# A change to a kernel

A Trainium2 kernel in Tile. Each change is traced through the code before it is run; then its result is given, and at the end why.

## The inputs

The reference program's inputs, by name, type and shape:

~~~text
x: float32 [2, 128, 64, 64]
L0_conv_ln1_w: float32 [128]
L0_conv_w_qkv: float32 [640, 128]
L0_conv_w_dw: float32 [640, 1, 3, 3]
L0_conv_temperature: float32 [4, 1, 1]
L0_conv_w_po: float32 [128, 128]
L0_conv_ln2_w: float32 [128]
L0_conv_w_proj: float32 [128, 128]
L0_conv_b_proj: float32 [128]
L1_conv_w2: float32 [128, 128, 1, 3]
L1_conv_p6w: float32 [1, 128, 7, 1]
L1_conv_w7: float32 [128, 1, 1, 5]
L1_conv_w8: float32 [128, 1, 5, 5]
L1_conv_p9w: float32 [1, 1, 7, 128]
L2_conv_kr_w: float32 [32, 32, 64, 33]
L2_conv_kr_x: float32 [32, 32, 64, 33]
L2_conv_kr_y: float32 [32, 32, 64, 33]
L2_conv_kr_z: float32 [32, 32, 64, 33]
L2_conv_ki_w: float32 [32, 32, 64, 33]
L2_conv_ki_x: float32 [32, 32, 64, 33]
L2_conv_ki_y: float32 [32, 32, 64, 33]
L2_conv_ki_z: float32 [32, 32, 64, 33]
L3_conv_wq: float32 [128, 128]
L3_conv_bq: float32 [128]
L3_conv_wk: float32 [128, 128]
L3_conv_bk: float32 [128]
L3_conv_wv: float32 [128, 128]
L3_conv_bv: float32 [128]
~~~

## The kernel

This version passes the check below. Parts that the changes do not touch are left out, as marked.

~~~python
import math
from contextlib import ExitStack
import numpy as np
import concourse.bass as bass
import concourse.tile as tile
from concourse import mybir
from concourse._compat import with_exitstack
F32 = mybir.dt.float32
AF = mybir.ActivationFunctionType
ALU = mybir.AluOpType
AX = mybir.AxisListType
PSUM = bass.MemoryType.PSUM
B, C, H, W = 2, 128, 64, 64
S = H * W
CH = 512
NCH = S // CH
ROWS = CH // W
NQT = S // 128
# ... lines 19 to 29 left out
    first = dict(k)
# ... lines 31 to 67 left out
    where, at, parts = {}, 0, []
    for name, a in blocks.items():
        full = np.zeros((128, a.shape[1]), np.float32)
# ... lines 71 to 86 left out
    for n, _ in enumerate(main):
        if n % every == every - 1:
            next(side, None)
    for _ in side:
        pass
def _group_stats(nc, pool, psum_tile, x, cst, eps_t):
    st = pool.tile([128, NCH, 6], F32, tag="gn_st", name="gn_st")
    for c in range(NCH):
        nc.vector.bn_stats(st[:, c, :], x[:, c * CH : (c + 1) * CH])
    mv = pool.tile([128, 2], F32, tag="gn_mv", name="gn_mv")
    nc.vector.bn_aggr(mv, st)
    pm = psum_tile()
    nc.tensor.matmul(pm[:, 0:1], cst["group"], mv[:, 0:1], start=True, stop=True)
    mean = pool.tile([128, 1], F32, tag="gn_mean", name="gn_mean")
    nc.vector.tensor_copy(mean, pm[:, 0:1])
    d = pool.tile([128, 1], F32, tag="gn_d", name="gn_d")
    nc.vector.tensor_sub(d, mv[:, 0:1], mean)
    e = pool.tile([128, 1], F32, tag="gn_e", name="gn_e")
    nc.vector.scalar_tensor_tensor(e, d, d, mv[:, 1:2], ALU.mult, ALU.add)
    pv = psum_tile()
    nc.tensor.matmul(pv[:, 0:1], cst["group"], e, start=True, stop=True)
    sd = pool.tile([128, 1], F32, tag="gn_sd", name="gn_sd")
    nc.scalar.activation(sd, pv[:, 0:1], AF.Sqrt, bias=eps_t)
    rstd = pool.tile([128, 1], F32, tag="gn_rstd", name="gn_rstd")
    nc.vector.reciprocal(rstd, sd)
    return mean, rstd
def _normalized(nc, out, x, mean, rstd):
    nc.vector.tensor_scalar(out, x, mean, rstd, ALU.subtract, ALU.mult)
# ... lines 115 to 123 left out
    pm = pool.tile([128, nh, NQT, NCH], F32, tag="max_part", name="max_part")
# ... lines 125 to 129 left out
                ps = ps_pool.tile([128, 2, CH], F32, tag="sp", name="ps_max")
# ... lines 131 to 143 left out
        pt = ps_pool.tile([128, 2, CH], F32, tag="sp", name="ps_maxt")
# ... lines 145 to 150 left out
def _attn_pass(nc, p_pool, ps_pool, acc_pool, blocks, q, k, values, hs, d, nh, done):
    waiting = []
    acc = [None]
    def multiply(qb, kt, p, w):
        if kt == 0 and p == 0:
            acc[0] = acc_pool.tile([128, CH], F32, tag="acc", name="ps_acc")
        for jj in range(2):
            r = hs * (p + jj)
            nc.tensor.matmul(
                acc[0][r : r + hs, :],
                values(kt, p + jj),
                w[:, jj, :],
                start=(kt == 0),
                stop=(kt == NQT - 1),
            )
        if kt == NQT - 1 and p + 2 == nh:
            done(qb, acc[0])
    for qb in range(NCH):
        qm = blocks[qb % len(blocks)]
        _own_rows(nc, qm, q, slice(qb * CH, (qb + 1) * CH), hs, d + 1, nh)
        for kt in range(NQT):
            for p in range(0, nh, 2):
                ps = ps_pool.tile([128, 2, CH], F32, tag="sp", name="ps_s")
# ... lines 174 to 183 left out
                waiting.append((qb, kt, p, w))
                if len(waiting) > 1:
                    multiply(*waiting.pop(0))
# ... lines 187 to 191 left out
def _layer0_general(ctx, tc, X, a, cst, eps5):
    nc = tc.nc
    HS, D, NH = 64, 32, 2
    one = ctx.enter_context(tc.tile_pool(name="l0_one", bufs=1))
    small = ctx.enter_context(tc.tile_pool(name="l0_small", bufs=2))
    spp = ctx.enter_context(tc.tile_pool(name="l0_sp", bufs=3, space=PSUM))
    accp = ctx.enter_context(tc.tile_pool(name="l0_acc", bufs=2, space=PSUM))
    def sp():
        return spp.tile([128, 2, CH], F32, tag="sp", name="ps_sp")
    def acc():
        return accp.tile([128, CH], F32, tag="acc", name="ps_acc")
    ident = cst["ident"]
    w_po = one.tile([128, 128], F32, name="w_po")
# ... lines 205 to 207 left out
    ln1 = _col(nc, one, a["L0_conv_ln1_w"], "ln1")
    ln2 = _col(nc, one, a["L0_conv_ln2_w"], "ln2")
    b_pr = _col(nc, one, a["L0_conv_b_proj"], "b_pr")
    temp = one.tile([128, 1], F32, name="temp")
# ... lines 212 to 215 left out
    wc = one.tile([128, 9, 5 * C], F32, name="wc")
    with tc.tile_pool(name="l0_w", bufs=2) as wp:
        w_qkv = wp.tile([128, 5 * C], F32, name="w_qkv", bufs=1)
        nc.sync.dma_start(w_qkv, a["L0_conv_w_qkv"])
        for t in range(9):
            w_dw = wp.tile([128, 5 * C], F32, name="w_dw")
# ... lines 222 to 225 left out
    vt = one.tile([128, NQT, 2, 3, 32], F32, name="vt")
# ... lines 227 to 233 left out
    def inverse_std(pool, y):
        pc = acc()
        nc.tensor.matmul(pc, cst["center"], y, start=True, stop=True)
        sq = pool.tile([128, CH], F32, tag="ch", name="sq")
        nc.scalar.activation(sq, pc, AF.Square)
        pv = acc()
        nc.tensor.matmul(pv, cst["mean"], sq, start=True, stop=True)
        sd = pool.tile([128, CH], F32, tag="ch", name="sd")
        nc.scalar.activation(sd, pv, AF.Sqrt, bias=eps5)
        r = pool.tile([128, CH], F32, tag="ch", name="r")
        nc.vector.reciprocal(r, sd)
        return r
    def convolved(xn, grp, c):
        ps = acc()
        out = ps.rearrange("p (h w) -> p h w", w=W)
        for t in range(9):
            nc.tensor.matmul(
                out,
                wc[:, t, grp * C : (grp + 1) * C],
                xn[:, c * ROWS + t // 3 : (c + 1) * ROWS + t // 3, t % 3 : t % 3 + W],
                start=(t == 0),
                stop=(t == 8),
            )
        return ps
    def top(t):
        return _max_pass(nc, small, spp, ident, max_blocks, qs[t], ks[t], HS, D, NH)
    def inverse_norm(pool, ss, name):
        n = pool.tile([128, 1], F32, tag=name, name=name)
        nc.vector.tensor_reduce(n, ss, AX.X, ALU.add)
        nc.scalar.activation(n, n, AF.Sqrt)
        nc.vector.tensor_scalar_max(n, n, 1e-12)
        nc.vector.reciprocal(n, n)
        return n
    for b in range(B):
        x = X[:, b, :]
        with tc.tile_pool(name="l0_xn", bufs=1) as xp, tc.tile_pool(name="l0_ch", bufs=5) as cp:
            mean, rstd = _group_stats(nc, small, acc, x, cst, eps5)
            xn = xp.tile([128, H + 2, W + 2], F32, name="xn")
# ... lines 272 to 276 left out
                g = cp.tile([128, CH], F32, tag="ch", name="g")
# ... lines 278 to 287 left out
            ss = small.tile([128, 4, NCH], F32, tag="ss", name="ss")
# ... lines 289 to 291 left out
                    junk = cp.tile([128, CH], F32, tag="ch", name="junk")
# ... lines 293 to 302 left out
            sc = small.tile([128, 1], F32, tag="sc", name="sc")
# ... lines 304 to 311 left out
            def channels_and_values():
                gram = sp()
                for c in range(NCH):
                    raw = cp.tile([128, 2, CH], F32, tag="ch2", name="raw", bufs=2)
                    for n, grp in ((0, 3), (1, 4)):
                        ps = convolved(xn, grp, c)
                        junk = cp.tile([128, CH], F32, tag="ch", name="junk")
# ... lines 319 to 321 left out
                    tok = cp.tile([128, 2, CH], F32, tag="ch2", name="tok", bufs=2)
# ... lines 323 to 343 left out
                g2 = small.tile([128, 128], F32, tag="g2", name="g2", bufs=1)
                nc.vector.tensor_scalar_mul(g2, gram[:, 0, :128], nk2)
                pt = sp()
# ... lines 347 to 358 left out
                a2 = small.tile([128, 128], F32, tag="a2", name="a2", bufs=1)
# ... lines 360 to 364 left out
                for c in range(NCH):
                    ps = convolved(xn, 2, c)
                    v = cp.tile([128, CH], F32, tag="ch", name="v")
                    nc.scalar.copy(v, ps)
                    yield
                    po = acc()
                    nc.tensor.matmul(po, a2, v, start=True, stop=True)
                    nc.scalar.copy(o[:, c * CH : (c + 1) * CH], po)
                    pt = sp()
# ... lines 374 to 384 left out
        with tc.tile_pool(name="l0_p", bufs=3) as pp, tc.tile_pool(name="l0_fin", bufs=5) as cp:
            q_blocks = _zero_blocks(nc, cp, 2, NH, CH, "q_block")
            def attend(t):
                def values(kt, j):
                    return vt[:, kt, t, j : j + 2, :].rearrange("p a d -> p (a d)")
                def done(qb, ac):
                    cols = slice(qb * CH, (qb + 1) * CH)
                    rec = cp.tile([128, CH], F32, tag="ch", name="rec")
# ... lines 393 to 396 left out
                    o1 = cp.tile([128, CH], F32, tag="ch", name="o1")
                    rows = slice(64 * t, 64 * t + 64)
# ... lines 399 to 411 left out
            for c in range(NCH):
                cols = slice(c * CH, (c + 1) * CH)
                ps = acc()
                nc.tensor.matmul(ps, w_po, o[:, cols], start=True, stop=True)
                y = cp.tile([128, CH], F32, tag="ch", name="y")
                nc.scalar.copy(y, ps)
                r = inverse_std(cp, y)
                yn = cp.tile([128, CH], F32, tag="ch", name="yn")
# ... lines 420 to 424 left out
def _layer1(ctx, tc, X, a, cst, eps5):
    nc = tc.nc
    one = ctx.enter_context(tc.tile_pool(name="l1_one", bufs=1))
    two = ctx.enter_context(tc.tile_pool(name="l1_two", bufs=2))
    psp = ctx.enter_context(tc.tile_pool(name="l1_ps", bufs=4, space=PSUM))
    pcp = ctx.enter_context(tc.tile_pool(name="l1_pc", bufs=1, space=PSUM))
    ident = cst["ident"]
    def bank():
        return psp.tile([128, CH], F32, tag="bank", name="ps_bank")
    w2 = one.tile([128, 3, C], F32, name="w2")
# ... lines 435 to 448 left out
    for b in range(B):
        x = X[:, b, :]
        xi = x.rearrange("p (h w) -> p h w", w=W)
        mean, rstd = _group_stats(nc, two, bank, x, cst, eps5)
# ... lines 453 to 463 left out
        for u in range(0, 32, 4):
# ... lines 465 to 467 left out
            pt = bank()
# ... lines 469 to 480 left out
        for c in range(NCH):
            ps = bank()
            pv = ps.rearrange("p (h w) -> p h w", w=W)
# ... lines 484 to 518 left out
        for c in range(NCH):
            ps = bank()
            pv = ps.rearrange("p (h w) -> p h w", w=W)
# ... lines 522 to 537 left out
            cols = slice(c * CH, (c + 1) * CH)
            nc.vector.tensor_add(x[:, cols], ps, x[:, cols])
@with_exitstack
def _layer2(ctx, tc, X, a, cst, src, eps5):
    nc = tc.nc
    one = ctx.enter_context(tc.tile_pool(name="l2_one", bufs=1))
    wpool = ctx.enter_context(tc.tile_pool(name="l2_w", bufs=3))
    two = ctx.enter_context(tc.tile_pool(name="l2_two", bufs=2))
    psp = ctx.enter_context(tc.tile_pool(name="l2_ps", bufs=2, space=PSUM))
    ident = cst["ident"]
# ... lines 548 to 551 left out
    for b in range(B):
        x = X[:, b, :]
        mean, rstd = _group_stats(nc, two, bank, x, cst, eps5)
        for w0 in range(0, W, 4):
# ... lines 556 to 559 left out
            pt = bank()
# ... lines 561 to 566 left out
            gt = two.tile([128, 256], F32, name="gt")
# ... lines 568 to 583 left out
    for f0 in range(0, H, FROWS):
# ... lines 585 to 599 left out
        for pair in range(0, FROWS, 2):
            e = two.tile([128, 2, FW, 4, B, 3], F32, name="e")
            for fl in range(2):
                fh = f0 + pair + fl
                m = min(fh, H - fh)
                for b in range(B):
                    pt = bank()
# ... lines 607 to 613 left out
                    yt = two.tile([128, CH], F32, name="yt")
# ... lines 615 to 647 left out
        for b in range(B):
            pt = bank()
# ... lines 650 to 660 left out
            pq = bank()
            for gq in range(FROWS):
                nc.tensor.matmul(
                    pq[:, gq * 128 : (gq + 1) * 128],
# ... lines 665 to 669 left out
            for gq in range(FROWS):
                fh = f0 + gq
                dst = z[:, b, :, :, min(fh, H - fh)].rearrange("p w c -> p c w")
                got = pq[:, gq * 128 : (gq + 1) * 128].rearrange("p (c w) -> p c w", c=2)
# ... lines 674 to 677 left out
    for b in range(B):
        xi = X[:, b, :].rearrange("p (h w) -> p h w", w=W)
        for w0 in range(0, W, 4):
            pt = bank()
            for i in range(4):
                nc.tensor.transpose(
                    pt[: 2 * FH, i * 128 : (i + 1) * 128],
                    z[:, b, w0 + i, :, :].rearrange("p c f -> p (c f)"),
                    ident,
                )
            zt = two.tile([2 * FH, 4, 128], F32, name="zt")
            nc.scalar.copy(zt.rearrange("p i c -> p (i c)"), pt[: 2 * FH, :])
            po = bank()
            for i in range(4):
                nc.tensor.matmul(
                    po[:, i * H : (i + 1) * H], zt[:, i, :], k["inv_h"], start=True, stop=True
                )
            dst = xi[:, :, w0 : w0 + 4].rearrange("p h w -> p w h")
            nc.vector.tensor_add(dst, po[:, : 4 * H].rearrange("p (w h) -> p w h", w=4), dst)
@with_exitstack
def _layer3_general(ctx, tc, X, a, cst, src, out, eps5):
    nc = tc.nc
    HS, D, NH = 32, 16, 4
    SCALE = 1.0 / math.sqrt(C)
    one = ctx.enter_context(tc.tile_pool(name="l3_one", bufs=1))
    qkp = ctx.enter_context(tc.tile_pool(name="l3_qk", bufs=2))
    two = ctx.enter_context(tc.tile_pool(name="l3_two", bufs=2))
    pp = ctx.enter_context(tc.tile_pool(name="l3_p", bufs=3))
    spp = ctx.enter_context(tc.tile_pool(name="l3_sp", bufs=3, space=PSUM))
    accp = ctx.enter_context(tc.tile_pool(name="l3_acc", bufs=2, space=PSUM))
    ident = cst["ident"]
    k3 = _load_consts(nc, one, src, 2)
    def sp():
        return spp.tile([128, 2, CH], F32, tag="sp", name="ps_sp")
# ... lines 712 to 722 left out
    nc.sync.dma_start(bv, a["L3_conv_bv"].to_broadcast([128, 192]))
    max_blocks = _zero_blocks(nc, one, 3, NH, 128, "max_block")
    q_blocks = _zero_blocks(nc, one, 2, NH, CH, "q_block")
    def normalized(b):
        x = X[:, b, :]
        mean, rstd = _group_stats(nc, two, lambda: sp()[:, 0, :], x, cst, eps5)
        g = one.tile([128, S], F32, tag="g", name="g")
        for c in range(NCH):
            cols = slice(c * CH, (c + 1) * CH)
            _normalized(nc, g[:, cols], x[:, cols], mean, rstd)
        return g
    def queries_keys(g, t):
        q = qkp.tile([128, S], F32, tag="q", name="q")
        k = qkp.tile([128, S], F32, tag="k", name="k")
        for c in range(NCH):
            cols = slice(c * CH, (c + 1) * CH)
            ps = sp()
            nc.tensor.matmul(ps[:, 0, :], wq[:, t, :], g[:, cols], start=True, stop=True)
            nc.tensor.matmul(ps[:, 1, :], wk[:, t, :], g[:, cols], start=True, stop=True)
            nc.vector.tensor_scalar(
                q[:, cols], ps[:, 0, :], bq[:, t : t + 1], SCALE, ALU.add, ALU.mult
            )
            nc.vector.tensor_scalar_add(k[:, cols], ps[:, 1, :], bk[:, t : t + 1])
        return q, k
    def all_values(g):
        vt = one.tile([128, NQT, 4, 3, 16], F32, tag="vt", name="vt")
        for kt in range(0, NQT, 4):
            ps = sp()
            for i in range(4):
                got = ps[:, i // 2, (i % 2) * 192 : (i % 2 + 1) * 192]
                nc.tensor.matmul(
                    got, g[:, (kt + i) * 128 : (kt + i + 1) * 128], wv, start=True, stop=True
                )
            for i in range(4):
                got = ps[:, i // 2, (i % 2) * 192 : (i % 2 + 1) * 192]
                to = vt[:, kt + i].rearrange("p g a d -> p (g a d)")
                nc.vector.tensor_add(to, got, bv)
        return vt
    def attend(b, t, q, k, vt):
        rows = slice(64 * t, 64 * t + 64)
        def values(kt, j):
            i = j % 2
            return vt[:, kt, 2 * t + j // 2, i : i + 2, :].rearrange("p a d -> p (a d)")
        def done(qb, ac):
            cols = slice(qb * CH, (qb + 1) * CH)
            u = two.tile([128, CH], F32, tag="ch", name="u", bufs=4)
            nc.vector.tensor_copy(u, ac)
            ps = sp()
            nc.tensor.matmul(ps[rows, 0, :], k3["sel_out"], u, start=True, stop=True)
            nc.tensor.matmul(ps[rows, 1, :], k3["sel_sum"], u, start=True, stop=True)
            rec = two.tile([128, CH], F32, tag="ch", name="rec", bufs=4)
            nc.vector.reciprocal(rec[rows, :], ps[rows, 1, :])
            o = two.tile([128, CH], F32, tag="ch", name="o", bufs=4)
            nc.vector.tensor_mul(o[rows, :], ps[rows, 0, :], rec[rows, :])
            nc.vector.tensor_add(o[rows, :], o[rows, :], X[rows, b, cols])
            nc.sync.dma_start(out[b, rows, cols], o[rows, :])
        return _attn_pass(
            nc, pp, spp, accp, q_blocks, q, k, values, HS, D, NH, done
        )
    def top(q, k):
        return _max_pass(nc, two, spp, ident, max_blocks, q, k, HS, D, NH)
    g = normalized(0)
    qk = [queries_keys(g, 0)]
    for _ in top(*qk[0]):
        pass
    for b in range(B):
        vt = all_values(g)
        qk.append(queries_keys(g, 1))
        _weave(attend(b, 0, *qk[-2], vt), top(*qk[-1]), 1)
        if b + 1 < B:
            g = normalized(b + 1)
            qk.append(queries_keys(g, 0))
            _weave(attend(b, 1, *qk[-2], vt), top(*qk[-1]), 1)
        else:
            for _ in attend(b, 1, *qk[-1], vt):
                pass
LIMIT = 60.0
def _attn_four(nc, p_pool, ps_pool, q, k, multiply):
    waiting = []
    for qb in range(NCH):
        for kt in range(NQT):
            ps = [ps_pool.tile([128, 2, CH], F32, tag="sp", name="ps_s") for _ in range(2)]
            for j in range(4):
                rows = slice(32 * j, 32 * j + 32)
                nc.tensor.matmul(
                    ps[j // 2][:, j % 2, :],
                    k[rows, kt * 128 : (kt + 1) * 128],
                    q[rows, qb * CH : (qb + 1) * CH],
                    start=True,
                    stop=True,
                )
            w = []
            for p in range(2):
                w.append(p_pool.tile([128, 2, CH], F32, tag="weights", name="weights"))
                nc.scalar.activation(w[p], ps[p], AF.Exp)
            waiting.append((qb, kt, w))
            if len(waiting) > 1:
                multiply(*waiting.pop(0))
            yield
    for x in waiting:
        multiply(*x)
    yield
def _all_ones_blocks(nc, pool):
    t = pool.tile([128, 128], F32, name="head_sum")
    nc.gpsimd.memset(t, 0.0)
# ... lines 828 to 839 stand in the diff
    def sp():
        return spp.tile([128, 2, CH], F32, tag="sp", name="ps_sp")
# ... lines 842 to 847 stand in the diff
    nc.sync.dma_start(w_pr, a["L0_conv_w_proj"])
    ln1 = _col(nc, one, a["L0_conv_ln1_w"], "ln1")
    ln2 = _col(nc, one, a["L0_conv_ln2_w"], "ln2")
    b_pr = _col(nc, one, a["L0_conv_b_proj"], "b_pr")
    temp = one.tile([128, 1], F32, name="temp")
    for h in range(4):
        nc.sync.dma_start(
# ... lines 855 to 970 stand in the diff
            nc.vector.tensor_scalar(
                lg[hh, :], pt[hh, 0, hh], nq2[hh, :], temp[hh, :], ALU.mult, ALU.mult
            )
        nm = small.tile([128, 1], F32, tag="nm2", name="nm2")
        nc.vector.tensor_reduce(nm, lg, AX.X, ALU.max, negate=True)
        sm = small.tile([128, 1], F32, tag="sm2", name="sm2")
        nc.scalar.activation(lg, lg, AF.Exp, bias=nm, accum_out=sm)
        nc.vector.reciprocal(sm, sm)
        a2 = small.tile([128, 128], F32, tag="a2", name="a2", bufs=1)
        nc.gpsimd.memset(a2, 0.0)
# ... lines 981 to 1038 stand in the diff
    SCALE = 1.0 / math.sqrt(C)
    one = ctx.enter_context(tc.tile_pool(name="f3_one", bufs=1))
    qkp = ctx.enter_context(tc.tile_pool(name="f3_qk", bufs=2))
    two = ctx.enter_context(tc.tile_pool(name="f3_two", bufs=2))
    pp = ctx.enter_context(tc.tile_pool(name="f3_p", bufs=6))
    spp = ctx.enter_context(tc.tile_pool(name="f3_sp", bufs=3, space=PSUM))
    accp = ctx.enter_context(tc.tile_pool(name="f3_acc", bufs=2, space=PSUM))
    k3 = _load_consts(nc, one, src, 2)
    def sp():
        return spp.tile([128, 2, CH], F32, tag="sp", name="ps_sp")
    wq = one.tile([128, 2, 128], F32, name="wq")
    nc.sync.dma_start(wq, a["L3_conv_wq"])
    wk = one.tile([128, 2, 128], F32, name="wk")
    nc.sync.dma_start(wk, a["L3_conv_wk"])
    wv = one.tile([128, 192], F32, name="wv")
    nc.sync.dma_start(wv, a["L3_conv_wv"])
    bq = one.tile([128, 2], F32, name="bq")
    nc.sync.dma_start(bq, a["L3_conv_bq"])
    bk = one.tile([128, 2], F32, name="bk")
    nc.sync.dma_start(bk, a["L3_conv_bk"])
    bv = one.tile([128, 192], F32, name="bv")
    nc.sync.dma_start(bv, a["L3_conv_bv"].to_broadcast([128, 192]))
    head_sum = _all_ones_blocks(nc, one)
    def normalized(b):
        x = X[:, b, :]
        mean, rstd = _group_stats(nc, two, lambda: sp()[:, 0, :], x, cst, eps5)
        g = one.tile([128, S], F32, tag="g", name="g")
        for c in range(NCH):
            cols = slice(c * CH, (c + 1) * CH)
            _normalized(nc, g[:, cols], x[:, cols], mean, rstd)
        return g
    def queries_keys(g, b, t):
        q = qkp.tile([128, S], F32, tag="q", name="q")
        k = qkp.tile([128, S], F32, tag="k", name="k")
        for c in range(NCH):
            cols = slice(c * CH, (c + 1) * CH)
            ps = sp()
            nc.tensor.matmul(ps[:, 0, :], wq[:, t, :], g[:, cols], start=True, stop=True)
            nc.tensor.matmul(ps[:, 1, :], wk[:, t, :], g[:, cols], start=True, stop=True)
            nc.vector.tensor_scalar(
                q[:, cols], ps[:, 0, :], bq[:, t : t + 1], SCALE, ALU.add, ALU.mult
            )
            nc.vector.tensor_scalar_add(k[:, cols], ps[:, 1, :], bk[:, t : t + 1])
        mq = two.tile([128, 1], F32, tag="mq", name="mq")
        nc.vector.tensor_reduce(mq, q, AX.X, ALU.max, apply_absolute_value=True)
        mk = two.tile([128, 1], F32, tag="mk", name="mk")
        nc.vector.tensor_reduce(mk, k, AX.X, ALU.max, apply_absolute_value=True)
        nc.vector.tensor_mul(mq, mq, mk)
        ps = sp()
        nc.tensor.matmul(ps[:, 0, 0:1], head_sum, mq, start=True, stop=True)
        n = 1 + 2 * b + t
        nc.vector.tensor_copy(worst[:, n : n + 1], ps[:, 0, 0:1])
        return q, k
    def all_values(g):
        vt = one.tile([128, NQT, 4, 3, 16], F32, tag="vt", name="vt")
        for kt in range(0, NQT, 4):
            ps = sp()
            for i in range(4):
                got = ps[:, i // 2, (i % 2) * 192 : (i % 2 + 1) * 192]
                nc.tensor.matmul(
                    got, g[:, (kt + i) * 128 : (kt + i + 1) * 128], wv, start=True, stop=True
                )
            for i in range(4):
                got = ps[:, i // 2, (i % 2) * 192 : (i % 2 + 1) * 192]
                to = vt[:, kt + i].rearrange("p g a d -> p (g a d)")
                nc.vector.tensor_add(to, got, bv)
        return vt
    def attend(b, t, q, k, vt):
        rows = slice(64 * t, 64 * t + 64)
        acc = [None]
        def multiply(qb, kt, w):
            if kt == 0:
                acc[0] = accp.tile([128, CH], F32, tag="acc", name="ps_acc")
            for j in range(4):
                i = j % 2
                nc.tensor.matmul(
                    acc[0][32 * j : 32 * j + 32, :],
                    vt[:, kt, 2 * t + j // 2, i : i + 2, :].rearrange("p a d -> p (a d)"),
                    w[j // 2][:, i, :],
                    start=(kt == 0),
                    stop=(kt == NQT - 1),
                )
            if kt == NQT - 1:
                done(qb, acc[0])
        def done(qb, ac):
            cols = slice(qb * CH, (qb + 1) * CH)
            u = two.tile([128, CH], F32, tag="ch", name="u", bufs=4)
            nc.vector.tensor_copy(u, ac)
            ps = sp()
            nc.tensor.matmul(ps[rows, 0, :], k3["sel_out"], u, start=True, stop=True)
            nc.tensor.matmul(ps[rows, 1, :], k3["sel_sum"], u, start=True, stop=True)
            rec = two.tile([128, CH], F32, tag="ch", name="rec", bufs=4)
            nc.vector.reciprocal(rec[rows, :], ps[rows, 1, :])
            o = two.tile([128, CH], F32, tag="ch", name="o", bufs=4)
            nc.vector.tensor_mul(o[rows, :], ps[rows, 0, :], rec[rows, :])
            nc.vector.tensor_add(o[rows, :], o[rows, :], X[rows, b, cols])
            nc.sync.dma_start(out[b, rows, cols], o[rows, :])
        return _attn_four(nc, pp, spp, q, k, multiply)
    for b in range(B):
        g = normalized(b)
        vt = all_values(g)
        for t in range(2):
            q, k = queries_keys(g, b, t)
            for _ in attend(b, t, q, k, vt):
                pass
def _inputs(tc, keep, a):
    nc = tc.nc
    X = keep.tile([128, B, S], F32, name="X")
    for b in range(B):
        for i in range(4):
            cols = slice(i * (S // 4), (i + 1) * (S // 4))
            nc.sync.dma_start(X[:, b, cols], a["x"][b, :, cols])
    cst = _load_consts(nc, keep, a["consts0"], 0)
    eps5 = keep.tile([128, 1], F32, name="eps5")
    nc.vector.memset(eps5, 1e-5)
    return X, cst, eps5
@with_exitstack
def _general(ctx, tc, a, out):
    keep = ctx.enter_context(tc.tile_pool(name="g_keep", bufs=1))
    X, cst, eps5 = _inputs(tc, keep, a)
    _layer0_general(tc, X, a, cst, eps5)
    _layer1(tc, X, a, cst, eps5)
    _layer2(tc, X, a, cst, a["consts1"], eps5)
    _layer3_general(tc, X, a, cst, a["consts2"], out, eps5)
@with_exitstack
def kernel_body(ctx, tc, a, out):
    nc = tc.nc
    flagp = ctx.enter_context(tc.tile_pool(name="flag", bufs=1))
    within = flagp.tile([1, 1], mybir.dt.int32, name="within")
    with tc.tile_pool(name="keep", bufs=1) as keep:
        X, cst, eps5 = _inputs(tc, keep, a)
        worst = keep.tile([128, 1 + 2 * B], F32, name="worst")
        _layer0(tc, X, a, cst, eps5, worst)
        _layer1(tc, X, a, cst, eps5)
        _layer2(tc, X, a, cst, a["consts1"], eps5)
        _layer3(tc, X, a, cst, a["consts2"], out, eps5, worst)
        with tc.tile_pool(name="flag_ps", bufs=1, space=PSUM) as fp:
            most = keep.tile([128, 1], F32, name="most")
            nc.vector.tensor_reduce(most, worst, AX.X, ALU.max)
            pt = fp.tile([1, 128], F32, name="ps_most")
            nc.tensor.transpose(pt, most, cst["ident"])
            top = keep.tile([1, 1], F32, name="top")
            nc.vector.tensor_reduce(top, pt, AX.X, ALU.max)
# ... lines 1182 to 1185 left out
def _laid_out(inputs):
    get = {k: np.asarray(v) for k, v in inputs.items()}
    a = {"x": get["x"].reshape(B, C, S)}
# ... lines 1189 to 1191 left out
    for k in ("w_qkv", "w_po", "w_proj"):
        a[f"L0_conv_{k}"] = get[f"L0_conv_{k}"].T
    a["L0_conv_w_dw"] = get["L0_conv_w_dw"].reshape(5 * C, 9).T
    a["L1_conv_w2"] = get["L1_conv_w2"].reshape(C, C, 3).transpose(1, 2, 0)
    a["L1_conv_p6w"] = get["L1_conv_p6w"].reshape(C, 7)
    a["L1_conv_w7"] = get["L1_conv_w7"].reshape(C, 5)
    a["L1_conv_w8"] = get["L1_conv_w8"].reshape(C, 25)
    a["L1_conv_p9w"] = get["L1_conv_p9w"].reshape(1, 7 * C)
    for part in "ri":
        for n in "wxyz":
            a[f"L2_conv_k{part}_{n}"] = get[f"L2_conv_k{part}_{n}"]
    for n in "qk":
        w = np.zeros((C, 8, 32), np.float32)
        w[:, :, :16] = get[f"L3_conv_w{n}"].T.reshape(C, 8, 16)
        bias = np.zeros((8, 32), np.float32)
# ... lines 1207 to 1212 left out
    bias = np.ones((4, 3, 16), np.float32)
    bias[:, ::2] = get["L3_conv_bv"].reshape(4, 2, 16)
    a["L3_conv_wv"], a["L3_conv_bv"] = w.reshape(C, 192), bias.reshape(1, 192)
    for i, (array, _) in enumerate(_CONSTS):
# ... lines 1217 to 1233 left out
~~~

## The check

Each version is built for the chip and then run in the instruction-level simulator with its race detector on. The run must end, and the outputs must be finite and agree with the reference within bounds. A version can fail by a data race, a semaphore race, a deadlock, NaN or inf, wrong values, a read of memory that it has not written, or a refusal by the build. The simulator fills memory that was never written with NaN and refuses most reads of bytes that still belong to an earlier tile. Tile gives a tile its slot at its first write; tiles of one tag take their slots in the order in which the code first writes them, while other ready work may be reordered; a deadlock over slots is found when the kernel is built.

## Change 1, to the kernel above

~~~diff
--- before.py
+++ after.py
@@ -828,12 +828,35 @@
     for j in range(4):
         nc.gpsimd.memset(t[32 * j : 32 * j + 32, 32 * j : 32 * j + 32], 1.0)
     return t
+BLOCKS = [(0, 16, 0, 15), (14, 16, 15, 14), (28, 16, 29, 14), (42, 16, 43, 14), (56, 8, 57, 7)]
+def _power(nc, pool, out, x, least, add, exponent):
+    nc.vector.tensor_scalar(out, x, least, add, ALU.max, ALU.add)
+    nc.gpsimd.tensor_tensor(out, out, exponent.to_broadcast(list(out.shape)), ALU.pow)
+def _group_stats_pow(nc, pool, psum_tile, x, cst, mhalf):
+    st = pool.tile([128, NCH, 6], F32, tag="gn_st", name="gn_st")
+    for c in range(NCH):
+        nc.vector.bn_stats(st[:, c, :], x[:, c * CH : (c + 1) * CH])
+    mv = pool.tile([128, 2], F32, tag="gn_mv", name="gn_mv")
+    nc.vector.bn_aggr(mv, st)
+    pm = psum_tile()
+    nc.tensor.matmul(pm[:, 0:1], cst["group"], mv[:, 0:1], start=True, stop=True)
+    mean = pool.tile([128, 1], F32, tag="gn_mean", name="gn_mean")
+    nc.vector.tensor_copy(mean, pm[:, 0:1])
+    d = pool.tile([128, 1], F32, tag="gn_d", name="gn_d")
+    nc.vector.tensor_sub(d, mv[:, 0:1], mean)
+    e = pool.tile([128, 1], F32, tag="gn_e", name="gn_e")
+    nc.vector.scalar_tensor_tensor(e, d, d, mv[:, 1:2], ALU.mult, ALU.add)
+    pv = psum_tile()
+    nc.tensor.matmul(pv[:, 0:1], cst["group"], e, start=True, stop=True)
+    rstd = pool.tile([128, 1], F32, tag="gn_rstd", name="gn_rstd")
+    _power(nc, pool, rstd, pv[:, 0:1], 0.0, 1e-5, mhalf)
+    return mean, rstd
 @with_exitstack
 def _layer0(ctx, tc, X, a, cst, eps5, worst):
     nc = tc.nc
     one = ctx.enter_context(tc.tile_pool(name="f0_one", bufs=1))
     small = ctx.enter_context(tc.tile_pool(name="f0_small", bufs=2))
-    cp = ctx.enter_context(tc.tile_pool(name="f0_ch", bufs=5))
+    cp = ctx.enter_context(tc.tile_pool(name="f0_ch", bufs=4))
     pp = ctx.enter_context(tc.tile_pool(name="f0_p", bufs=6))
     spp = ctx.enter_context(tc.tile_pool(name="f0_sp", bufs=3, space=PSUM))
     accp = ctx.enter_context(tc.tile_pool(name="f0_acc", bufs=2, space=PSUM))
@@ -842,6 +865,12 @@
     def acc():
         return accp.tile([128, CH], F32, tag="acc", name="ps_acc")
     ident = cst["ident"]
+    mhalf = one.tile([128, 1], F32, name="mhalf")
+    nc.vector.memset(mhalf, -0.5)
+    w_qkv = one.tile([128, 5 * C], F32, name="w_qkv")
+    nc.sync.dma_start(w_qkv, a["L0_conv_w_qkv"])
+    w_dw = one.tile([9, 5 * C], F32, name="w_dw")
+    nc.sync.dma_start(w_dw, a["L0_conv_w_dw"])
     w_po = one.tile([128, 128], F32, name="w_po")
     nc.sync.dma_start(w_po, a["L0_conv_w_po"])
     w_pr = one.tile([128, 128], F32, name="w_pr")
@@ -855,116 +884,199 @@
             temp[32 * h : 32 * h + 32, :], a["L0_conv_temperature"][h].to_broadcast([32, 1])
         )
     nc.vector.tensor_scalar_mul(worst[:, 0:1], temp, -32.0)
-    nc.vector.scalar_tensor_tensor(
-        worst[:, 0:1], temp, 32.0, worst[:, 0:1], ALU.mult, ALU.max
-    )
+    nc.vector.scalar_tensor_tensor(worst[:, 0:1], temp, 32.0, worst[:, 0:1], ALU.mult, ALU.max)
     ones = one.tile([128, 32], F32, name="ones")
     nc.gpsimd.memset(ones, 1.0)
-    wc = one.tile([128, 9, 5 * C], F32, name="wc")
-    with tc.tile_pool(name="f0_w", bufs=2) as wp:
-        w_qkv = wp.tile([128, 5 * C], F32, name="w_qkv", bufs=1)
-        nc.sync.dma_start(w_qkv, a["L0_conv_w_qkv"])
+    wd = one.tile([128, 5, 9], F32, name="wd")
+    pw = acc()
+    for g in range(5):
+        nc.tensor.transpose(pw[:, g * 9 : g * 9 + 9], w_dw[:, g * C : (g + 1) * C], ident[:9, :9])
+    nc.vector.tensor_copy(wd.rearrange("p g t -> p (g t)"), pw[:, :45])
+    dq = one.tile([128, 9, C], F32, name="dq")
+    for t in range(9):
+        nc.vector.tensor_scalar_mul(dq[:, t, :], ident, wd[:, 0, t : t + 1])
+    pads = [one.tile([128, 17, W + 2], F32, name=f"pad{i}") for i in range(4)]
+    for p in pads:
+        nc.gpsimd.memset(p, 0.0)
+    turn = [0]
+    q1 = one.tile([128, S], F32, name="q1")
+    k1 = one.tile([128, S], F32, name="k1")
+    v = one.tile([128, S], F32, name="v")
+    vt = one.tile([128, NQT, C], F32, name="vt")
+    xn = one.tile([128, S], F32, name="xn")
+    def pointwise(grp, blk):
+        a0, n, o0, _ = BLOCKS[blk]
+        pad = pads[turn[0] % len(pads)]
+        turn[0] += 1
+        ps = sp()
+        for i in range(0, n, ROWS):
+            nc.tensor.matmul(
+                ps[:, i // ROWS, :],
+                w_qkv[:, grp * C : (grp + 1) * C],
+                xn[:, (a0 + i) * W : (a0 + i + ROWS) * W],
+                start=True,
+                stop=True,
+            )
+        r0 = a0 - (o0 - 1)
+        if blk == 0:
+            nc.gpsimd.memset(pad[:, 0, :], 0.0)
+        if blk == len(BLOCKS) - 1:
+            nc.gpsimd.memset(pad[:, n, :], 0.0)
+        nc.scalar.copy(
+            pad[:, r0 : r0 + n, 1 : W + 1],
+            ps.rearrange("p k (h w) -> p (k h) w", w=W)[:, :n, :],
+        )
+        return pad
+    def depthwise(grp, blk, pad, out):
+        on = BLOCKS[blk][3]
         for t in range(9):
-            w_dw = wp.tile([128, 5 * C], F32, name="w_dw")
-            nc.scalar.dma_start(w_dw, a["L0_conv_w_dw"][t : t + 1, :].to_broadcast([128, 5 * C]))
-            nc.vector.tensor_mul(wc[:, t, :], w_qkv, w_dw)
-    def inverse_std(pool, y):
-        pc = acc()
-        nc.tensor.matmul(pc, cst["center"], y, start=True, stop=True)
-        sq = pool.tile([128, CH], F32, tag="ch", name="sq")
-        nc.scalar.activation(sq, pc, AF.Square)
-        pv = acc()
-        nc.tensor.matmul(pv, cst["mean"], sq, start=True, stop=True)
-        sd = pool.tile([128, CH], F32, tag="ch", name="sd")
-        nc.scalar.activation(sd, pv, AF.Sqrt, bias=eps5)
-        r = pool.tile([128, CH], F32, tag="ch", name="r")
-        nc.vector.reciprocal(r, sd)
-        return r
-    def convolved(xn, grp, c):
-        ps = acc()
-        out = ps.rearrange("p (h w) -> p h w", w=W)
-        for t in range(9):
-            nc.tensor.matmul(
-                out,
-                wc[:, t, grp * C : (grp + 1) * C],
-                xn[:, c * ROWS + t // 3 : (c + 1) * ROWS + t // 3, t % 3 : t % 3 + W],
-                start=(t == 0),
-                stop=(t == 8),
-            )
-        return ps
-    def inverse_norm(pool, ss, name):
-        n = pool.tile([128, 1], F32, tag=name, name=name)
+            win = pad[:, t // 3 : t // 3 + on, t % 3 : t % 3 + W]
+            if t == 0:
+                nc.vector.tensor_scalar_mul(out, win, wd[:, grp, 0:1])
+            else:
+                nc.vector.scalar_tensor_tensor(
+                    out, win, wd[:, grp, t : t + 1], out, ALU.mult, ALU.add
+                )
+            yield
+    def rows_of(t, blk):
+        _, _, o0, on = BLOCKS[blk]
+        return t[:, o0 * W : (o0 + on) * W].rearrange("p (h w) -> p h w", w=W)
+    def squares(t, at):
+        junk = cp.tile([128, 2 * CH], F32, tag="junk", name="junk", bufs=1)
+        n = t.free_size()
+        nc.scalar.activation(junk[:, :n], t, AF.Square, accum_out=at)
+    def inverse_norm(ss, name):
+        n = small.tile([128, 1], F32, tag=name, name=name)
         nc.vector.tensor_reduce(n, ss, AX.X, ALU.add)
-        nc.scalar.activation(n, n, AF.Sqrt)
-        nc.vector.tensor_scalar_max(n, n, 1e-12)
-        nc.vector.reciprocal(n, n)
+        _power(nc, small, n, n, 1e-24, 0.0, mhalf)
         return n
-    for b in range(B):
+    def layer_norm(y):
+        st = small.tile([128, 4, 6], F32, tag="ln_st", name="ln_st")
+        mv = small.tile([128, 4, 2], F32, tag="ln_mv", name="ln_mv")
+        for t in range(4):
+            nc.vector.bn_stats(st[:, t, :], y[:, t, :])
+        for t in range(4):
+            nc.vector.bn_aggr(mv[:, t, :], st[:, t, :])
+        r = small.tile([128, 4], F32, tag="ln_r", name="ln_r")
+        _power(nc, small, r, mv[:, :, 1], 0.0, 1e-5, mhalf)
+        out = cp.tile([128, 4, C], F32, tag="ch", name="ln_out")
+        nc.vector.tensor_mul(out, y, r.unsqueeze(2).to_broadcast([128, 4, C]))
+        return out
+    def normalize(b):
         x = X[:, b, :]
-        q1 = one.tile([128, S], F32, name="q1")
-        k1 = one.tile([128, S], F32, name="k1")
-        vt = one.tile([128, NQT, C], F32, name="vt")
-        o = one.tile([128, S], F32, name="o")
-        mean, rstd = _group_stats(nc, small, acc, x, cst, eps5)
-        xn = one.tile([128, H + 2, W + 2], F32, name="xn")
-        nc.gpsimd.memset(xn[:, 0, :], 0.0)
-        nc.gpsimd.memset(xn[:, H + 1, :], 0.0)
-        nc.gpsimd.memset(xn[:, 1 : H + 1, 0:1], 0.0)
-        nc.gpsimd.memset(xn[:, 1 : H + 1, W + 1 : W + 2], 0.0)
+        mean, rstd = _group_stats_pow(nc, small, lambda: sp()[:, 0, :], x, cst, mhalf)
+        yield
         for c in range(NCH):
+            cols = slice(c * CH, (c + 1) * CH)
             g = cp.tile([128, CH], F32, tag="ch", name="g")
-            _normalized(nc, g, x[:, c * CH : (c + 1) * CH], mean, rstd)
-            r = inverse_std(cp, g)
-            nc.vector.scalar_tensor_tensor(
-                xn[:, 1 + c * ROWS : 1 + (c + 1) * ROWS, 1 : W + 1],
-                g.rearrange("p (h w) -> p h w", w=W),
-                ln1,
-                r.rearrange("p (h w) -> p h w", w=W),
-                ALU.mult,
-                ALU.mult,
-            )
-        ss = small.tile([128, 4, NCH], F32, tag="ss", name="ss")
-        for n, to in ((0, q1), (1, k1)):
-            for c in range(NCH):
-                ps = convolved(xn, n, c)
-                junk = cp.tile([128, CH], F32, tag="ch", name="junk")
-                nc.scalar.activation(junk, ps, AF.Square, accum_out=ss[:, n, c : c + 1])
-                nc.vector.tensor_copy(to[:, c * CH : (c + 1) * CH], ps)
-        nq = inverse_norm(small, ss[:, 0, :], "nq1")
-        nk = inverse_norm(small, ss[:, 1, :], "nk1")
+            _normalized(nc, g, x[:, cols], mean, rstd)
+            ps = sp()
+            for t in range(4):
+                nc.tensor.transpose(
+                    ps[:, 0, t * 128 : (t + 1) * 128], g[:, t * 128 : (t + 1) * 128], ident
+                )
+            gt = layer_norm(ps[:, 0, :].rearrange("p (t c) -> p t c", t=4))
+            for t in range(4):
+                nc.tensor.transpose(ps[:, 1, t * 128 : (t + 1) * 128], gt[:, t, :], ident)
+            nc.scalar.mul(xn[:, cols], ps[:, 1, :], ln1)
+            yield
+    def queries_keys(ss):
+        for blk, (_, _, o0, on) in enumerate(BLOCKS):
+            pq = pointwise(0, blk)
+            pk = pointwise(1, blk)
+            for n, r0 in enumerate(range(0, on, ROWS)):
+                rn = min(ROWS, on - r0)
+                ps = acc()
+                for t in range(9):
+                    nc.tensor.matmul(
+                        ps[:, : rn * W].rearrange("p (h w) -> p h w", w=W),
+                        dq[:, t, :],
+                        pq[:, r0 + t // 3 : r0 + t // 3 + rn, t % 3 : t % 3 + W],
+                        start=(t == 0),
+                        stop=(t == 8),
+                    )
+                i = 2 * blk + n
+                squares(ps[:, : rn * W], ss[:, 0, i : i + 1])
+                nc.scalar.copy(q1[:, (o0 + r0) * W : (o0 + r0 + rn) * W], ps[:, : rn * W])
+            for _ in depthwise(1, blk, pk, rows_of(k1, blk)):
+                pass
+            squares(k1[:, o0 * W : (o0 + on) * W], ss[:, 1, blk : blk + 1])
+            yield
+    def scale_queries(ss):
+        nq = inverse_norm(ss[:, 0, : 2 * len(BLOCKS)], "nq1")
+        nk = inverse_norm(ss[:, 1, : len(BLOCKS)], "nk1")
         sc = small.tile([128, 1], F32, tag="sc", name="sc")
         nc.vector.scalar_tensor_tensor(sc, nq, nk, temp, ALU.mult, ALU.mult)
-        nc.vector.tensor_scalar_mul(q1, q1, sc)
-        gram = sp()
-        for c in range(NCH):
-            raw = cp.tile([128, 2, CH], F32, tag="ch2", name="raw", bufs=2)
-            for n, grp in ((0, 3), (1, 4)):
-                ps = convolved(xn, grp, c)
-                junk = cp.tile([128, CH], F32, tag="ch", name="junk")
-                nc.scalar.activation(junk, ps, AF.Square, accum_out=ss[:, 2 + n, c : c + 1])
-                nc.vector.tensor_copy(raw[:, n, :], ps)
-            tok = cp.tile([128, 2, CH], F32, tag="ch2", name="tok", bufs=2)
-            pt = sp()
+        for c in range(0, NCH, 2):
+            cols = slice(c * CH, (c + 2) * CH)
+            nc.vector.tensor_scalar_mul(q1[:, cols], q1[:, cols], sc)
+    ready = [0]
+    def values(blks):
+        for blk in blks:
+            pad = pointwise(2, blk)
+            yield from depthwise(2, blk, pad, rows_of(v, blk))
+            _, _, o0, on = BLOCKS[blk]
+            upto = (o0 + on) * W // 128
+            ps = sp()
+            first, n = ready[0], upto - ready[0]
+            for t in range(n):
+                nc.tensor.transpose(
+                    ps[:, t // 4, t % 4 * 128 : (t % 4 + 1) * 128],
+                    v[:, (first + t) * 128 : (first + t + 1) * 128],
+                    ident,
+                )
+            nc.scalar.copy(
+                vt[:, first:upto, :],
+                ps.rearrange("p k (t c) -> p (k t) c", c=C)[:, :n, :],
+            )
+            ready[0] = upto
+            yield
+    def channel_attention(ss, w2):
+        gram = small.tile([128, 128], F32, tag="gram", name="gram", bufs=1)
+        for blk, (_, _, o0, on) in enumerate(BLOCKS):
+            qk = cp.tile([128, 2, 15 * W], F32, tag="qk2", name="qk2", bufs=1)
             for n in range(2):
-                for t in range(4):
-                    nc.tensor.transpose(
-                        pt[:, n, t * 128 : (t + 1) * 128], raw[:, n, t * 128 : (t + 1) * 128], ident
+                pad = pointwise(3 + n, blk)
+                yield from depthwise(
+                    3 + n, blk, pad, qk[:, n, : on * W].rearrange("p (h w) -> p h w", w=W)
+                )
+                squares(qk[:, n, : on * W], ss[:, 2 + n, blk : blk + 1])
+            todo = [(t, min(128, on * W - t)) for t in range(0, on * W, 128)]
+            for t0 in range(0, len(todo), 4):
+                ps = sp()
+                some = todo[t0 : t0 + 4]
+                for n in range(2):
+                    for i, (t, m) in enumerate(some):
+                        nc.tensor.transpose(
+                            ps[:m, n, i * 128 : (i + 1) * 128], qk[:, n, t : t + m], ident
+                        )
+                tok = cp.tile([128, 2, CH], F32, tag="tok", name="tok", bufs=1)
+                full = sum(m == 128 for _, m in some)
+                if full:
+                    nc.scalar.copy(tok[:, :, : full * 128], ps[:, :, : full * 128])
+                for i, (t, m) in enumerate(some[full:], full):
+                    nc.scalar.copy(
+                        tok[:m, :, i * 128 : (i + 1) * 128], ps[:m, :, i * 128 : (i + 1) * 128]
                     )
-            nc.scalar.copy(tok, pt)
-            for t in range(4):
-                nc.tensor.matmul(
-                    gram[:, 0, :128],
-                    tok[:, 1, t * 128 : (t + 1) * 128],
-                    tok[:, 0, t * 128 : (t + 1) * 128],
-                    start=(c == 0 and t == 0),
-                    stop=(c == NCH - 1 and t == 3),
-                )
-        nq2 = inverse_norm(small, ss[:, 2, :], "nq2")
-        nk2 = inverse_norm(small, ss[:, 3, :], "nk2")
-        g2 = small.tile([128, 128], F32, tag="g2", name="g2", bufs=1)
-        nc.vector.tensor_scalar_mul(g2, gram[:, 0, :128], nk2)
+                pg = sp()
+                for i, (t, m) in enumerate(some):
+                    nc.tensor.matmul(
+                        pg[:, 0, :128],
+                        tok[:m, 1, i * 128 : (i + 1) * 128],
+                        tok[:m, 0, i * 128 : (i + 1) * 128],
+                        start=(i == 0),
+                        stop=(i == len(some) - 1),
+                    )
+                if blk == 0 and t0 == 0:
+                    nc.vector.tensor_copy(gram, pg[:, 0, :128])
+                else:
+                    nc.vector.tensor_add(gram, pg[:, 0, :128], gram)
+                yield
+        nq2 = inverse_norm(ss[:, 2, : len(BLOCKS)], "nq2")
+        nk2 = inverse_norm(ss[:, 3, : len(BLOCKS)], "nk2")
+        nc.vector.tensor_scalar_mul(gram, gram, nk2)
         pt = sp()
-        nc.tensor.transpose(pt[:, 0, :128], g2, ident)
+        nc.tensor.transpose(pt[:, 0, :128], gram, ident)
         lg = small.tile([128, 32], F32, tag="lg", name="lg")
         for h in range(4):
             hh = slice(32 * h, 32 * h + 32)
@@ -981,58 +1093,80 @@
         for h in range(4):
             hh = slice(32 * h, 32 * h + 32)
             nc.vector.tensor_scalar_mul(a2[hh, hh], lg[hh, :], sm[hh, :])
-        for c in range(NCH):
-            ps = convolved(xn, 2, c)
-            v = cp.tile([128, CH], F32, tag="ch", name="v")
-            nc.scalar.copy(v, ps)
-            po = acc()
-            nc.tensor.matmul(po, a2, v, start=True, stop=True)
-            nc.vector.tensor_copy(o[:, c * CH : (c + 1) * CH], po)
-            pt = sp()
-            for t in range(4):
-                nc.tensor.transpose(
-                    pt[:, 0, t * 128 : (t + 1) * 128], v[:, t * 128 : (t + 1) * 128], ident
-                )
-            nc.scalar.copy(
-                vt[:, 4 * c : 4 * c + 4, :], pt[:, 0, :].rearrange("p (t d) -> p t d", t=4)
-            )
-        accs = [None, None]
-        def multiply(qb, kt, w):
-            if kt == 0:
-                accs[:] = [acc(), acc()]
-            for n in range(2):
-                for j in range(4):
-                    rows = slice(32 * j, 32 * j + 32)
-                    nc.tensor.matmul(
-                        accs[n][rows, :],
-                        ones if n else vt[:, kt, rows],
-                        w[j // 2][:, j % 2, :],
-                        start=(kt == 0),
-                        stop=(kt == NQT - 1),
-                    )
-            if kt == NQT - 1:
-                cols = slice(qb * CH, (qb + 1) * CH)
-                u = cp.tile([128, CH], F32, tag="ch", name="u")
-                nc.vector.tensor_copy(u, accs[0])
-                rec = cp.tile([128, CH], F32, tag="ch", name="rec")
-                nc.vector.tensor_copy(rec, accs[1])
-                nc.vector.reciprocal(rec, rec)
-                nc.vector.tensor_mul(u, u, rec)
-                nc.vector.tensor_add(o[:, cols], o[:, cols], u)
-        for _ in _attn_four(nc, pp, spp, q1, k1, multiply):
-            pass
+        yield
+        pt = sp()
+        nc.tensor.transpose(pt[:, 0, :128], a2, ident)
+        a2t = small.tile([128, 128], F32, tag="a2t", name="a2t", bufs=1)
+        nc.vector.tensor_copy(a2t, pt[:, 0, :128])
+        nc.tensor.matmul(pt[:, 1, :128], a2t, w_po, start=True, stop=True)
+        nc.vector.tensor_copy(w2, pt[:, 1, :128])
+        yield
+    accs = [None, None]
+    def multiply(qb, kt, w):
+        assert kt < ready[0]
+        if kt == 0:
+            accs[:] = [acc(), acc()]
+        for n in range(2):
+            for j in range(4):
+                rows = slice(32 * j, 32 * j + 32)
+                nc.tensor.matmul(
+                    accs[n][rows, :],
+                    ones if n else vt[:, kt, rows],
+                    w[j // 2][:, j % 2, :],
+                    start=(kt == 0),
+                    stop=(kt == NQT - 1),
+                )
+        if kt == NQT - 1:
+            cols = slice(qb * CH, (qb + 1) * CH)
+            u = cp.tile([128, CH], F32, tag="ch", name="u")
+            nc.vector.tensor_copy(u, accs[0])
+            rec = cp.tile([128, CH], F32, tag="ch", name="rec")
+            nc.vector.tensor_copy(rec, accs[1])
+            nc.vector.reciprocal(rec, rec)
+            nc.vector.tensor_mul(q1[:, cols], u, rec)
+    def finish(b, w2):
+        x = X[:, b, :]
         for c in range(NCH):
             cols = slice(c * CH, (c + 1) * CH)
-            ps = acc()
-            nc.tensor.matmul(ps, w_po, o[:, cols], start=True, stop=True)
-            y = cp.tile([128, CH], F32, tag="ch", name="y")
-            nc.scalar.copy(y, ps)
-            r = inverse_std(cp, y)
+            ps = sp()
+            for t in range(4):
+                tok = slice(c * CH + t * 128, c * CH + (t + 1) * 128)
+                y = ps[:, 0, t * 128 : (t + 1) * 128]
+                nc.tensor.matmul(y, q1[:, tok], w_po, start=True, stop=False)
+                nc.tensor.matmul(y, v[:, tok], w2, start=False, stop=True)
+            yt = layer_norm(ps[:, 0, :].rearrange("p (t c) -> p t c", t=4))
+            for t in range(4):
+                nc.tensor.transpose(ps[:, 1, t * 128 : (t + 1) * 128], yt[:, t, :], ident)
             yn = cp.tile([128, CH], F32, tag="ch", name="yn")
-            nc.vector.scalar_tensor_tensor(yn, y, ln2, r, ALU.mult, ALU.mult)
+            nc.scalar.mul(yn, ps[:, 1, :], ln2)
             pz = acc()
             nc.tensor.matmul(pz, w_pr, yn, start=True, stop=True)
             nc.vector.scalar_tensor_tensor(x[:, cols], pz, b_pr, x[:, cols], ALU.add, ALU.add)
+            yield
+    def run(gen):
+        for _ in gen:
+            pass
+    def chain(*gens):
+        for g in gens:
+            yield from g
+    run(normalize(0))
+    for b in range(B):
+        ss = small.tile([128, 4, 2 * len(BLOCKS)], F32, tag="ss", name="ss")
+        w2 = small.tile([128, 128], F32, tag="w2", name="w2", bufs=1)
+        ready[0] = 0
+        run(queries_keys(ss))
+        scale_queries(ss)
+        run(values((0, 1)))
+        side = [values((2, 3, 4)), channel_attention(ss, w2)]
+        if b + 1 < B:
+            side.append(normalize(b + 1))
+        side = chain(*side)
+        for n, _ in enumerate(_attn_four(nc, pp, spp, q1, k1, multiply)):
+            next(side, None)
+            if n < 32:
+                next(side, None)
+        run(side)
+        run(finish(b, w2))
 @with_exitstack
 def _layer3(ctx, tc, X, a, cst, src, out, eps5, worst):
     nc = tc.nc
~~~

### Trace

1. Diff in order.
- Hunk 1 adds `BLOCKS`, `_power` (a VectorE clamp-and-add, then a GpSimd `pow`), and `_group_stats_pow` with the `gn_*` tags. `cp` drops from 5 to 4 slots.
- Hunk 2 adds `mhalf`, `w_qkv` and `w_dw` [9, 640] in `one`.
- Hunk 3 replaces `wc` by `wd`, `dq`, four `pads` and long-lived `q1`, `k1`, `v`, `vt`, `xn`. It adds `pointwise`, `depthwise`, `squares`, `inverse_norm`, `layer_norm`, `normalize`, `queries_keys`, `scale_queries`, `values` and `channel_attention`.
- Hunk 4 adds `a2t`, `w2`, a new `multiply` with an assertion, `finish`, and the driver that weaves side generators into `_attn_four`.

2. `_power`: is every operand legal? `x` may be PSUM (`pv[:, 0:1]`), but only VectorE reads it. `out` is `rstd`, `n` or `r`, all SBUF tiles from `small`. GpSimd then reads `out` and `mhalf`, both SBUF. The Trainium skill, in its PSUM page, says GpSimd cannot touch PSUM, and here it does not. `mhalf` is written by `nc.vector.memset(mhalf, -0.5)` before use. For `layer_norm`, `mv[:, :, 1]` is [128, 4], matching `r`.

3. Weight set-up. `w_dw[:, g*C:(g+1)*C]` is 9 × 128, and its transpose goes to `pw[:, g*9 : g*9+9]`, 45 columns in one bank. The copy takes exactly `pw[:, :45]` into 5 × 9 floats. `dq[:, t, :]` is written for t = 0..8 and read for t = 0..8. Closed.

4. Halo geometry in `pointwise`.
- Block 0: a0=0, n=16, o0=0, so r0=1. The copy fills pad rows 1..16 and row 0 is zeroed. Output needs rows 0..16, since t//3 + 15 ends at 17.
- Block 2: a0=28, o0=29, so r0=0. Rows 0..15 hold image rows 28..43, and outputs 29..42 need just those.
- Block 4: a0=56, n=8, o0=57, r0=0. Rows 0..7 hold 56..63, and row 8 is zeroed by `pad[:, n, :]`. Outputs 57..63 need rows 0..8.

The outer columns stay zero from the full memset, as copies write only `1 : W + 1`. The `on` values sum to 15+14+14+14+7 = 64. In block 4 only `ps[:, 0, :]` is written, and `[:, :n, :]` with n=8 reads only that. The halo holds.

5. `queries_keys`, by hand for the statistics. The inner loop is `for n, r0 in enumerate(range(0, on, ROWS))` with ROWS = 8, and the column is `i = 2 * blk + n`.
- blk 0, on=15: r0 = 0, 8, so rn = 8, 7 and columns 0, 1.
- blk 2, on=14: r0 = 0, 8, so rn = 8, 6 and columns 4, 5.
- blk 4, on=7: `range(0, 7, 8)` yields only r0 = 0, so rn = 7 and column 8.

Column 9 gets no `accum_out`. Does anything else write it? `ss` comes from `small.tile([128, 4, 2 * len(BLOCKS)], ...)`, width 10. The driver follows with `w2`, `ready[0] = 0` and `run(queries_keys(ss))`, with no memset. Keys write `ss[:, 1, blk : blk + 1]`, another row. Channel attention writes rows 2 and 3, later in the code.

6. Who reads column 9? `scale_queries` calls `inverse_norm(ss[:, 0, : 2 * len(BLOCKS)], "nq1")`, which is columns 0..9. Its `nc.vector.tensor_reduce(n, ss, AX.X, ALU.add)` sums all ten, so one fp32 per partition is read that no instruction has written. At b = 0 the slot of `ss` is the tag's first, so no earlier tile of that tag left a value. The key call uses `: len(BLOCKS)`, five written columns, and is clean; rows 2 and 3 likewise. This is certain on every schedule.

7. Order of `vt` against `multiply`. `values((0, 1))` gives upto = 960//128 = 7, then 1856//128 = 14. Each further block costs ten `next` calls (nine in `depthwise`, one after the copy). Two calls per attention step bring 21, 28 and 32 after 10, 20 and 30 calls, i.e. after 15 steps. `multiply` with kt = 14 comes in step 15, so `assert kt < ready[0]` holds throughout. Transposes per block are 7, 7, 7, 7, 4, within the 8 positions of `ps`.

8. PSUM slots: 3 × 2 + 2 = 8 banks. During attention both `acc` slots are held; do side generators take `acc()`? `pointwise`, `values`, `channel_attention` and `normalize` all use `sp()`, and no yield falls while one of their `sp` tiles still awaits a later `sp` tile. `pg` is taken after the last read of `ps`. `queries_keys` and `finish` use `acc()` outside the attention. No slot cycle appears.

9. `channel_attention` tails. For 960 columns, `todo` ends in (896, 64): the second group has `full` = 3, and the partial tile is copied and multiplied only on `[:m]`. For 448 there are three full and one of 64. `qk[:, n, : on * W]` is at most 960 = 15·W. All reads are covered.

10. `finish`: each `y` pair opens with `start=True` and closes before the next column group begins, so clearing the bank's bits harms no open sum. `normalize(b + 1)` overwrites `xn` only after both earlier generators in `chain`, and `v` is untouched until the next batch.

11. Space, roughly: `one` near 111 kB, `cp` 24 kB, `pp` 24.6 kB, `X` 32.8 kB, with small tiles and constants of a few kB. That is below the roughly 208 KiB the SBUF page gives as usable, though the constants' exact size is in lines left out. `free_size()` is not defined in the printed lines.

12. Weighing. One certain fault stands: `ss[:, 0, 9]` is read by the reduction in `scale_queries` and never written, because the last block has one chunk of queries, not two. It is met before any attention of batch 0. The NaN fill there could also show as a NaN in `nq1`, but the root and first event is the unwritten read. The forecast is G, with E as the nearest alternative label.

Verdict before the run: it reads memory that it has not written, or goes out of bounds (chance of passing: 3 in 100).

### Result

The version read memory that it had not written, or went out of bounds.

~~~text
RuntimeError: Attempt to read data for sbuf tensor ss_390 (id: 78) accessed memory that's partially uninitialized
~~~

## Trying a fix

Steps 5 and 6 found this. The message's partially uninitialized `ss_390` is the `ss` tile, whose row 0 column 9 `scale_queries` reduces unwritten. A repair must stop the sum at column 8; the slice is the root, and zeroing `ss` would only pad it.

~~~diff
--- before.py
+++ after.py
@@ -1004,5 +1004,5 @@
             yield
     def scale_queries(ss):
-        nq = inverse_norm(ss[:, 0, : 2 * len(BLOCKS)], "nq1")
+        nq = inverse_norm(ss[:, 0, : 2 * len(BLOCKS) - 1], "nq1")
         nk = inverse_norm(ss[:, 1, : len(BLOCKS)], "nk1")
         sc = small.tile([128, 1], F32, tag="sc", name="sc")
~~~

Blocks 0 to 3 have two chunks of queries each and block 4 has one, so columns 0 to 8 are all written and the reduction now reads exactly those nine. No tile, slot or instruction is added, so space and PSUM banks stay as built. The remaining risk is a second fault in code after `scale_queries`, which the failed run never reached; the halo, tail and product arithmetic there all close by hand. Chance of passing: 89 in 100.

The patched version passed the check.

The run confirms that the nine-column sum is fully written and that no second fault that the check can see hid behind it; the patched version was not run on a chip. The patch cures the fault and gives up nothing. "A repair must stop the sum at column 8" is too strong: zeroing column 9 before the reduction also cures it. That the failed run "never reached" later code is unproven, since Tile may reorder ready work.

## Why change 1 failed

The check refuses a VectorE read of SBUF bytes that nothing has written, and a reduction reads every column of its slice. The kernel before the change kept one column per equal chunk: `ss` had width `NCH`, and a loop over all `NCH` chunks wrote each column before the sum. The repaired slice again matches what is written, and its chunks cover 15 + 14 + 14 + 14 + 7 = 64 rows.

On a chip (not run) whatever bytes lay in column 9 would be added to the query norm and scale `q1`, so the harm is real unless they happen to be negligible.

The trace in hindsight. Step 5 decided it by running the chunk loop for the last block, and step 6 followed the gap to the reduction; both hold. The recount agrees: `vt` limits 7, 14, 21, 28, 32, eight PSUM banks, and 24,064 bytes for `cp`. Step 11 rested partly on left-out constants and on `free_size()`, whose definition is not printed. The patched version, which differs only in the slice, settles both for the build, along with the assertion and slot questions of steps 7 and 8.

To carry over. When equal chunks become uneven blocks and partial sums go to column `2 * blk + n`, count the columns the last, shorter block really writes and compare them with the slice that the reduction reads.
